# A change to a kernel

A Trainium2 kernel in raw Bass. Each change is traced through the code before it is run; then its result is given, and at the end why.

## The kernel

This version passes the check below. Parts that the changes do not touch are left out, as marked.

~~~python
from contextlib import ExitStack
import numpy as np
import concourse.bass as bass
from concourse import mybir
ALU = mybir.AluOpType
ACT = mybir.ActivationFunctionType
AX = mybir.AxisListType
F32 = mybir.dt.float32
BF16 = mybir.dt.bfloat16
I32 = mybir.dt.int32
U32 = mybir.dt.uint32
P = 128
H = 16
HD = P // H
HG = 4
NG = H // HG
E = 8
TOP = 2
EPS = 1e-5
SCALE = float(HD) ** -0.5
TWO_ONES = float(np.array([0x3F803F80], np.uint32).view(np.float32)[0])
MASKED = -1e30
TERM = [(0, 0), (0, 1), (0, 2), (1, 0), (1, 1), (2, 0)]
TERMS = len(TERM)
ROWS = TERMS * HD
SHIFT = P - 2
SPREAD = 4
NPRE, NRSTD, NRES, NSPLIT = 4, 4, 14, 3
STACK_DMAS = TERMS
NTOP, NPLACE = 6, 7
def need(eng, sem, value):
    if isinstance(value, int) and value <= 0:
        return
    eng.wait_ge(sem, value)
def build(nc, x_in, w_qk, w_v, w_o, b_qk, b_v, b_o, ln1, ln2, gate_w, gate_b, e_w1, e_b1, e_w2, e_b2, out):
    B, T, D = x_in.shape
    assert D == P and T == 2 * P and B % 2 == 0 and B >= 10
    L, _, _, DFF = e_w1.shape
    FC = DFF // P
    NT = B * 2
    MAXJ = B
    JOBS = TOP * B + E
    REG = (MAXJ + 1) * T
    pe, act, dve, pool, sp = nc.tensor, nc.scalar, nc.vector, nc.gpsimd, nc.sync
    with ExitStack() as ctx:
        def sb(name, shape, dt=F32):
            return ctx.enter_context(nc.sbuf_tensor(name, shape, dt))
        def sem(name):
            return ctx.enter_context(nc.semaphore(name))
        bank = [ctx.enter_context(nc.psum_tensor(f"bank{i}", [P, 512], F32)) for i in range(8)]
        max_bank, exp_bank = bank[0:2], bank[2:4]
        pv_bank, pre_bank, mid_bank, post_bank = bank[4:8]
        v_bank, lg_bank = mid_bank[:, T:2 * T], post_bank[:, T:T + 2 * E]
        rank_bank, sum_bank = post_bank[:, T + 4 * E:T + 6 * E], post_bank[:, T + 6 * E:T + 7 * E]
        fold_bank = [pv_bank[:, n * P:(n + 1) * P] for n in range(3)]
        x_all = sb("x_all", [P, NT, P])
        f_all = sb("f_all", [P, NT, P])
        hT_all = sb("hT_all", [P, NT * P])
        wqk_s = sb("wqk_s", [P, 3, 2, P])
        wv_s = sb("wv_s", [P, 3, P])
        wo_s = sb("wo_s", [P, 3, P])
        bqk_s = sb("bqk_s", [P, 3, 2])
        bv_s = sb("bv_s", [P, 3, P])
        bo_s = sb("bo_s", [P, 3, P])
        ln1_s = sb("ln1_s", [P, 3, 2])
        ln2_s = sb("ln2_s", [P, L, 2])
        gw_s = sb("gw_s", [P, L, E])
        gb_s = sb("gb_s", [P, L, E])
        w1_s = sb("w1_s", [P, E, DFF])
        w2_s = sb("w2_s", [P, E, FC, P])
        b1_s = sb("b1_s", [P, L, E, FC])
        ident = sb("ident", [P, P])
        identb = sb("identb", [P, P], BF16)
        maskneg = sb("maskneg", [P, HG, P], BF16)
        ones = sb("ones", [P, P])
        power = sb("power", [P, 2])
        iota_e = sb("iota_e", [P, E])
        pre_st = sb("pre_st", [P, 2, 6])
        pre_mv = sb("pre_mv", [P, 2, 2, 2])
        pre_r = sb("pre_r", [P, 2, 2])
        xn = sb("xn", [P, 2, 2, P])
        xT = sb("xT", [P, 2, T])
        qkf = sb("qkf", [P, 2, T])
        rest = sb("rest", [P, 2, T])
        parts = sb("parts", [P, 2, 2, 3, T], BF16)
        stack = sb("stack", [P, 2, H, 2, T], BF16)
        vaug = sb("vaug", [P, 2, 2, H, 32])
        negm = sb("negm", [P, 2, 2, HG])
        mparts = sb("mparts", [P, 2, 2, 2, HG], BF16)
        mT = sb("mT", [2 * HG, 2, T], BF16)
        prob1 = sb("prob1", [P, 2, HG, P])
        prob0 = sb("prob0", [P, 2, HG, T])
        oT = sb("oT", [P, 2, NG, T])
        rden = sb("rden", [P, 2, H])
        on = sb("on", [P, 2, 2, P])
        onT = sb("onT", [P, 2, T])
        att = sb("att", [P, 2, 2, P])
        post_st = sb("post_st", [P, 2, 6])
        post_mv = sb("post_mv", [P, 2, 2, 2])
        post_r = sb("post_r", [P, 2, 2])
        st2 = sb("st2", [P, 2, 6])
        mv2 = sb("mv2", [P, 2, 2, 2])
        r2 = sb("r2", [P, 2, 2])
        hn = sb("hn", [P, 2, 2, P])
# ... lines 105 to 117 left out
        before = sb("before", [P, P], BF16)
# ... lines 119 to 134 left out
        tb = prob1[:, 0].rearrange("p h q -> p (h q)")
        assert max(JOBS * E, NT * TOP * E) <= HG * P
        nj, js = sb("nj", [P, E]), sb("js", [P, E])
        total = sb("total", [P, 1])
# ... lines 139 to 149 left out
        x_routed = nc.dram_tensor("x_routed", [E * REG + T, P], F32, kind="Internal").ap()
        y_routed = nc.dram_tensor("y_routed", [JOBS * T, P], F32, kind="Internal").ap()
        const_ok, waited = sem("const_ok"), sem("waited")
        vconst_ok, qstack_ok, kstack_ok = sem("vconst_ok"), sem("qstack_ok"), sem("kstack_ok")
        x_first, x_rest = sem("x_first"), sem("x_rest")
# ... lines 155 to 161 left out
        row_dma = [sem("row_dma0"), sem("row_dma1")]
        max_ps, max_done, negmax = sem("max_ps"), sem("max_done"), sem("negmax")
        maxT_ps, mT_sb = sem("maxT_ps"), sem("mT_sb")
        sT_ps, exp_done, sel_done, pv_ps, ot_sb = sem("sT_ps"), sem("exp_done"), sem("sel_done"), sem("pv_ps"), sem("ot_sb")
# ... lines 166 to 181 left out
        SMALL, LATER = 5 * 16, 7 * 16
# ... lines 183 to 185 left out
            def __init__(self, v, par, phase):
                self.v, self.par, self.phase = v, par, phase
                self.b = v - phase * B
        def item(step, d):
            n, par, phase, lo, hi = step
            if isinstance(n, int):
                v = n + d
                return Item(v, v % 2, v // B) if lo <= v < hi else None
            return Item(n + d, (par + d) % 2, phase)
        def step_phase(step):
            n, par, phase, lo, hi = step
            return 2 if lo == 2 * B else 1
        def group(step, k, lag):
            d, g = divmod(k - lag, NG)
            return item(step, d), g
        def run_steps(eng, slot, lo, hi):
            def peeled(a, b):
                for n in range(a, b):
                    for k in range(NG):
                        slot((n, n % 2, None, lo, hi), k)
            at = lo - (3 if hi == 3 * B else 2)
            for phase in range(lo // B, hi // B):
                first, last = phase * B + (6 if phase == 1 else 4), phase * B + B - (4 if phase == 2 else 2)
                peeled(at, first)
                with eng.Fori(first, last - 1, 2) as n:
                    for d in range(2):
                        for k in range(NG):
                            slot((n + d, d, phase, lo, hi), k)
                at = last
            peeled(at, hi + (6 if hi == 2 * B else 3))
        def behind(slot, step, then):
            def both(at, k):
                slot(at, k)
                n = (at[0] - step) * NG + k if isinstance(at[0], int) else -1
                if 0 <= n < len(then):
                    then[n]()
            return both
        def alone(eng):
            eng.sem_inc(waited, 1)
        def unit(i, g, u):
            return 12 * i.v + 3 * g + u + 1
        def stack_ready(i):
            return 8 * STACK_DMAS * (i.v + (2 if i.par == 0 else 1))
        def rows_ready(i, g):
            return 32 * i.v + 16 * (g // 2 + 1)
        def pe_max(i, g, u):
            p0 = HG * g
            if g == 0 and u == 0:
                pe.wait_ge(stack_dma[i.par], stack_ready(i))
            need(pe, max_done, unit(i, g, u) - 2)
            bk = max_bank[(g + u) % 2]
            q, k = stack[0:SHIFT, i.par, :, 0], stack[0:SHIFT, i.par, :, 1]
            if u == 0:
                o = bk[:].rearrange("p (h k) -> p h k", h=HG)
                nc.tensor.matmul(o, identb[:], maskneg[:], start=True, stop=False, skip_group_check=True)
                for h in range(HG):
                    m = nc.tensor.matmul(o[:, h], q[:, p0 + h, 0:P], k[:, p0 + h, 0:P],
                                         start=False, stop=True, skip_group_check=True)
            else:
                o = bk[:].rearrange("p (h k) -> p h k", h=2)
                nc.tensor.matmul(o[:, :, P:T], identb[:], maskneg[:, 0:2], start=True, stop=False,
                                 skip_group_check=True)
                for h in range(2):
                    hh = p0 + 2 * (u - 1) + h
                    m = nc.tensor.matmul(o[:, h], q[:, hh, P:T], k[:, hh, :],
                                         start=False, stop=True, skip_group_check=True)
            m.then_inc(max_ps, 1)
        def pe_scores(i, g, u):
            p0 = HG * g
            if u == 0:
                pe.wait_ge(row_dma[g % 2], rows_ready(i, g))
            need(pe, exp_done, unit(i, g, u) - 2)
            bk = exp_bank[(g + u) % 2]
            q, k = stack[:, i.par, :, 0], stack[:, i.par, :, 1]
            if u == 0:
                for h in range(HG):
                    m = nc.tensor.matmul(bk[:, h * P:(h + 1) * P], k[:, p0 + h, P:T], q[:, p0 + h, P:T],
                                         start=True, stop=True)
            else:
                for h in range(2):
                    hh = p0 + 2 * (u - 1) + h
                    m = nc.tensor.matmul(bk[:, h * T:(h + 1) * T], k[:, hh, 0:P], q[:, hh, :],
                                         start=True, stop=True)
            m.then_inc(sT_ps, 1)
        def pe_values(i, g):
            G = 4 * i.v + g
            need(pe, v_sb, i.v + 1)
            pe.wait_ge(sel_done, 2 * G + 2)
            need(pe, ot_sb, G)
            for kb in range(2):
                for h in range(HG):
                    o = pv_bank[32 * h:32 * h + 32, kb * P:T]
                    w = vaug[:, i.par, kb, HG * g + h]
                    m = nc.tensor.matmul(o, w, (prob0, prob1)[kb][:, g % 2, h], start=kb == 0, stop=kb == 1,
                                         skip_group_check=True)
            m.then_inc(pv_ps, 1)
        def pe_max_T(i, g):
            G = 4 * i.v + g
            pe.wait_ge(negmax, 2 * G + 2)
            need(pe, mT_sb, G)
            o = mid_bank[0:2 * HG, 0:P].bitcast(BF16)
            for qb in range(2):
                m = nc.tensor.transpose(o[:, qb * P:(qb + 1) * P],
                                        mparts[:, g % 2, qb].rearrange("p a h -> p (a h)"), identb[:])
            m.then_inc(maxT_ps, 1)
        def pe_xT(i):
            pe.wait_ge(xn_ok, 2 * i.v + 2)
            need(pe, qkf_sb, 4 * i.v)
            for j in range(2):
                m = nc.tensor.transpose(pre_bank[:, j * P:(j + 1) * P], xn[:, i.par, j], ident[:])
            m.then_inc(xT_ps, 1)
        def pe_qk(i):
            pe.wait_ge(xT_sb, i.v + 1)
            if i.v - 4 >= B if isinstance(i.v, int) else i.phase > 0:
                pe.wait_ge(hT_sb, i.v - 4 - B + 1)
            for t in range(2):
                m = nc.tensor.matmul(pre_bank[:, t * T:(t + 1) * T], wqk_s[:, i.phase, t], xT[:, i.par],
                                     start=True, stop=True)
            m.then_inc(qk_ps, 1)
        def pe_v(i):
            for j in range(2):
                m = nc.tensor.matmul(v_bank[:, j * P:(j + 1) * P], xT[:, i.par, j * P:(j + 1) * P],
                                     wv_s[:, i.phase], start=True, stop=True)
            m.then_inc(v_ps, 1)
        def pe_o1(i, qb):
            if qb == 0:
                pe.wait_ge(ot_sb, 4 * i.v + 4)
                need(pe, res, NRES * (i.v - 1) + 1)
            else:
                pe.wait_ge(attn_n, 4 * i.v + 2)
            for g in range(NG):
                m = nc.tensor.transpose(post_bank[:, g * P:(g + 1) * P], oT[:, i.par, g, qb * P:(qb + 1) * P],
                                        ident[:])
            m.then_inc(o1_ps, 1)
        def pe_o2(i):
            pe.wait_ge(attn_n, 4 * i.v + 4)
            for qb in range(2):
                m = nc.tensor.transpose(post_bank[:, qb * P:(qb + 1) * P], on[:, i.par, qb], ident[:])
            m.then_inc(o2_ps, 1)
        def pe_o3(i):
            pe.wait_ge(onT_sb, i.v + 1)
            for qb in range(2):
                m = nc.tensor.matmul(post_bank[:, qb * P:(qb + 1) * P], onT[:, i.par, qb * P:(qb + 1) * P],
                                     wo_s[:, i.phase], start=True, stop=True)
            m.then_inc(o3_ps, 1)
        def pe_hT(i):
            pe.wait_ge(res, NRES * i.v + NRES)
            end = (2 if i.v < 2 * B else 3) * B if isinstance(i.v, int) else None
            pe.wait_ge(qkf_sb, 4 * (min(i.v + 4, end) if end else i.v + 4))
            for j in range(2):
                m = nc.tensor.transpose(pre_bank[:, T + j * P:T + (j + 1) * P], hn[:, i.par, j], ident[:])
            m.then_inc(hT_ps, 1)
        def pe_logits(i):
            pe.wait_ge(hT_sb, i.v - B + 1)
            need(pe, lg_sb, i.v - B)
            for j in range(2):
                m = nc.tensor.matmul(lg_bank[:, j * E:(j + 1) * E], hT[:, i.par, j * P:(j + 1) * P],
                                     gw_s[:, 0], start=True, stop=True)
            m.then_inc(lg_ps, 1)
        def pe_rank(i):
            u = i.v - B
            pe.wait_ge(placed, NPLACE * u + 2)
            a = either[:].rearrange("p t e -> p (t e)")
            nc.tensor.matmul(rank_bank, before[:], a, start=True, stop=False, skip_group_check=True)
            nc.tensor.matmul(rank_bank[:, E:2 * E], onesb[:], either[:, 0], start=False, stop=True,
                             skip_group_check=True)
            nc.tensor.matmul(sum_bank, onesb[:], either[:, 0], start=True, stop=False, skip_group_check=True)
            nc.tensor.matmul(sum_bank, onesb[:], either[:, 1], start=False, stop=True,
                             skip_group_check=True).then_inc(rank_ps, 1)
        def pe_slot(step, k):
            first = item(step, -4)
# ... lines 357 to 408 left out
        def act_exp(i, g, u):
            act.wait_ge(sT_ps, unit(i, g, u))
            if u == 0:
                need(act, pv_ps, 4 * i.v + g - 1)
            bk = exp_bank[(g + u) % 2]
            if u == 0:
                o, s = prob1[:, g % 2].rearrange("p h q -> p (h q)"), bk[:]
            else:
                o, s = prob0[:, g % 2, 2 * u - 2:2 * u].rearrange("p h q -> p (h q)"), bk[:]
            nc.scalar.activation(o, s, ACT.Exp, scale=SCALE).then_inc(exp_done, 1)
        def act_oT(i, g):
            act.wait_ge(pv_ps, 4 * i.v + g + 1)
            if g == 0:
                need(act, o1_ps, 2 * (i.v - 2) + 2)
            nc.scalar.copy(oT[:, i.par, g], pv_bank[:, 0:T]).then_inc(ot_sb, 1)
        def act_mT(i, g):
            act.wait_ge(maxT_ps, 4 * i.v + g + 1)
            need(act, row_dma[g % 2], rows_ready(i, g) - 16)
            nc.scalar.copy(mT[:, g % 2], mid_bank[0:2 * HG, 0:P].bitcast(BF16)).then_inc(mT_sb, 1)
        def act_qk(i, t):
            if t == 0:
                act.wait_ge(qk_ps, i.v + 1)
                need(act, split, NSPLIT * (i.v - 1) + 1)
                need(act, stack_dma[i.par], stack_ready(i) - 16 * STACK_DMAS)
            for o in (qkf[:, t], parts[:, i.par, t, 0]):
                nc.scalar.activation(o, pre_bank[:, t * T:(t + 1) * T], ACT.Identity,
                                     bias=bqk_s[:, i.phase, t:t + 1]).then_inc(qkf_sb, 1)
        def act_values(i):
            act.wait_ge(v_ps, i.v + 1)
            need(act, pv_ps, 4 * (i.v - 2) + 4)
            if isinstance(i.v, int) and i.v == 0:
                act.wait_ge(kstack_ok, 2)
            nc.scalar.copy(vaug[:, i.par].rearrange("p j h c -> p (j h) c")[:, :, 0:HD],
                           v_bank.rearrange("p (s d) -> p s d", d=HD)).then_inc(v_sb, 1)
        def pe_fold_T():
            pe.wait_ge(later_ld, LATER)
            for n in range(3):
                m = nc.tensor.transpose(fold_bank[n], bv_s[:, n], ident[:])
            m.then_inc(fold_ps, 1)
        def act_fold():
            act.wait_ge(fold_ps, 1)
            for n in range(3):
                nc.scalar.copy(bvT[:, n], fold_bank[n]).then_inc(fold_sb, 1)
        def pe_fold():
            pe.wait_ge(fold_sb, 3)
            for n in range(3):
                m = nc.tensor.matmul(fold_bank[n], bvT[:, n], wo_s[:, n], start=True, stop=True)
            m.then_inc(fold_ps, 1)
        def dve_fold():
            dve.wait_ge(fold_ps, 2)
            for n in range(3):
                nc.vector.tensor_tensor(bo_s[:, n], fold_bank[n], bo_s[:, n], ALU.add).then_inc(bo_ok, 1)
        def act_part(i):
            act.wait_ge(split, NSPLIT * i.v + 1)
            nc.scalar.copy(parts[:, i.par, :, 1], rest[:]).then_inc(split, 1)
        def act_slot(step, k):
# ... lines 465 to 479 left out
                act_part(nxt)
            if k == 0 and older:
                act.wait_ge(o2_ps, older.v + 1)
                need(act, o3_ps, older.v - 1)
                nc.scalar.copy(onT[:, older.par], post_bank[:, 0:T]).then_inc(onT_sb, 1)
            if k == 3 and older and older.phase > 0:
                act.wait_ge(hT_ps, older.v - B + 1)
                if older.phase == 1:
                    need(act, lg_ps, older.v - B - 1)
                    rows = hT[:, older.par]
                else:
                    rows = hT_all[:, bass.ds(older.b * T, T)]
                nc.scalar.activation(rows, pre_bank[:, T:2 * T], ACT.Identity,
                                     scale=ln2_s[:, older.phase - 1, 0:1], bias=ln2_s[:, older.phase - 1, 1:2])\
                  .then_inc(hT_sb, 1)
            if ie:
                act_exp(ie, ge, 2)
            if k == 0 and nxt:
                act_qk(nxt, 1)
            if k == 3 and nxt2:
                act.wait_ge(xT_ps, nxt2.v + 1)
                need(act, v_ps, nxt2.v - 1)
                nc.scalar.activation(xT[:, nxt2.par], pre_bank[:, 0:T], ACT.Identity,
                                     scale=ln1_s[:, nxt2.phase, 0:1], bias=ln1_s[:, nxt2.phase, 1:2])\
                  .then_inc(xT_sb, 1)
        def dve_reduce(i, g, u):
            dve.wait_ge(max_ps, unit(i, g, u))
            if u == 0:
                need(dve, negmax, 2 * (4 * i.v + g) - 2)
            bk = max_bank[(g + u) % 2]
            if u == 0:
                o, s = negm[:, g % 2, 0], bk[:].rearrange("p (h k) -> p h k", h=HG)
            else:
                o, s = negm[:, g % 2, 1, 2 * u - 2:2 * u], bk[:].rearrange("p (h k) -> p h k", h=2)
            nc.vector.tensor_reduce(o, s, AX.X, ALU.max, negate=True).then_inc(max_done, 1)
        def dve_split_max(i, g):
            G = 4 * i.v + g
            dve.wait_ge(max_done, unit(i, g, 2))
            need(dve, maxT_ps, G - 1)
            nc.vector.tensor_copy(mparts[:, g % 2, :, 0], negm[:, g % 2]).then_inc(negmax, 1)
            dve.wait_ge(negmax, 2 * G + 1)
            nc.vector.tensor_tensor(mparts[:, g % 2, :, 1], negm[:, g % 2], mparts[:, g % 2, :, 0],
                                    ALU.subtract).then_inc(negmax, 1)
        def dve_norm(i, qb):
            dve.wait_ge(o1_ps, 2 * i.v + qb + 1)
            o = post_bank[:].rearrange("p (h c) -> p h c", c=32)
            need(dve, o2_ps, i.v - 1)
            nc.vector.reciprocal(rden[:, qb], o[:, :, HD]).then_inc(attn_n, 1)
            dve.wait_ge(attn_n, 4 * i.v + 2 * qb + 1)
            nc.vector.tensor_tensor(on[:, i.par, qb].rearrange("p (h d) -> p h d", d=HD), o[:, :, 0:HD],
                                    rden[:, qb].unsqueeze(2).to_broadcast([P, H, HD]),
                                    ALU.mult).then_inc(attn_n, 1)
        def dve_stats(src, st, s, base):
            need(dve, s, base)
            alone(dve)
            for j in range(2):
                nc.vector.bn_stats(st[:, j], src[j]).then_inc(s, 1)
        def dve_moments(st, mv, s, base):
            dve.wait_ge(s, base + 2)
            alone(dve)
            for j in range(2):
                nc.vector.bn_aggr(mv[:, j], st[:, j]).then_inc(s, 1)
        def tiles(t, i):
            return [t[:, bass.ds(2 * i.b + j, 1), :].rearrange("p a d -> p (a d)") for j in range(2)]
        def pair(t, i):
            return t[:, bass.ds(2 * i.b, 2), :]
        def dve_normal(dst, src, mv, r, s, last=1):
            for j in range(2):
                nc.vector.tensor_scalar(dst[j], src[j], mv[:, j, 0:1], r[:, j:j + 1],
                                        ALU.subtract, ALU.mult).then_inc(s, last if j else 1)
        def dve_residual(i):
            base = NRES * i.v
            dve.wait_ge(o3_ps, i.v + 1)
            nc.vector.tensor_tensor(att[:, i.par], post_bank[:, 0:T].rearrange("p (j d) -> p j d", j=2),
                                    bo_s[:, i.phase:i.phase + 1].to_broadcast([P, 2, P]),
                                    ALU.add).then_inc(res, 1)
            if i.phase > 0:
                dve.wait_ge(res, base + 1)
                nc.vector.tensor_tensor(pair(f_all, i), pair(f_all, i), att[:, i.par], ALU.add).then_inc(res, 1)
        def summed(i):
            return NRES * i.v + (2 if i.phase > 0 else 1)
        def dve_residual_stats(i):
            src = tiles(f_all, i) if i.phase > 0 else [att[:, i.par, j] for j in range(2)]
            dve_stats(src, post_st, res, summed(i))
        def dve_residual_moments(i):
            need(dve, post_rstd, NRSTD * (i.v - 2) + 2)
            dve_moments(post_st, post_mv[:, i.par], res, summed(i))
        def dve_normalise(i):
            dve.wait_ge(post_rstd, NRSTD * i.v + (2 if i.phase == 0 else NRSTD))
            if i.phase > 0:
                need(dve, hT_ps, i.v - B - 1)
                if i.phase == 1:
                    need(dve, hk_sb, i.v - B - 1)
                dve_normal([hn[:, i.par, j] for j in range(2)], tiles(f_all, i), post_mv[:, i.par],
                           post_r[:, i.par], res, NRES - 7)
            else:
                att_j = [att[:, i.par, j] for j in range(2)]
                dve_normal(att_j, att_j, post_mv[:, i.par], post_r[:, i.par], res)
        def dve_x(i):
            dve.wait_ge(res, NRES * i.v + 7)
            nc.vector.tensor_tensor(pair(x_all, i), pair(x_all, i), att[:, i.par], ALU.add).then_inc(res, 1)
        def dve_f(i):
            dve.wait_ge(post_rstd, NRSTD * i.v + NRSTD)
            dve_normal(tiles(f_all, i), tiles(x_all, i), mv2[:, i.par], r2[:, i.par], res)
        def dve_logits(i):
            dve.wait_ge(lg_ps, i.v - B + 1)
            need(dve, top, NTOP * (i.v - B))
            nc.vector.tensor_tensor(lgt[:], lg_bank.rearrange("p (j e) -> p j e", j=2),
                                    gb_s[:, 0:1].to_broadcast([P, 2, E]), ALU.add).then_inc(lg_sb, 1)
        def dve_top(i, piece):
            u = i.v - B
            at = NTOP * u
            if piece == 0:
                dve.wait_ge(lg_sb, u + 1)
                need(dve, top, at)
                alone(dve)
                for j in range(2):
                    nc.vector.max(out=mx[:, j], in_=lgt[:, j]).then_inc(top, 1)
            elif piece == 1:
                dve.wait_ge(top, at + 2)
                alone(dve)
                for j in range(2):
                    nc.vector.max_index(out=mi[:, j], in_max=mx[:, j], in_values=lgt[:, j]).then_inc(top, 1)
                gap = gap_all[:, bass.ds(2 * i.b, 2)]
                nc.vector.tensor_tensor(gap, mx[:, :, 1], mx[:, :, 0], ALU.subtract).then_inc(top, 1)
            else:
                dve.wait_ge(top, at + 4)
                alone(dve)
                nc.vector.tensor_copy(expert_all[:, bass.ds(2 * i.b, 2)], mi[:, :, 0:TOP]).then_inc(top, 1)
        def dve_place(i, piece):
            u = i.v - B
            at = NPLACE * u
            expert = expert_all[:, bass.ds(2 * i.b, 2)]
            place = place_all[:, bass.ds(2 * i.b, 2)]
# ... lines 614 to 622 left out
            elif piece == 1:
                dve.wait_ge(placed, at + 1)
                need(dve, rank_ps, u)
                nc.vector.tensor_tensor(either[:], onehot[:, :, 0], onehot[:, :, 1], ALU.add).then_inc(placed, 1)
            elif piece == 2:
                dve.wait_ge(rank_ps, u + 1)
                nc.vector.tensor_tensor(places[:], rank_bank.rearrange("p (t e) -> p t e", t=2),
                                        counts[:].unsqueeze(1).to_broadcast([P, 2, E]), ALU.add)\
                  .then_inc(placed, 1)
                dve.wait_ge(placed, at + 3)
                nc.vector.tensor_tensor(counts[:], sum_bank, counts[:], ALU.add).then_inc(placed, 1)
            elif piece == 3:
                dve.wait_ge(placed, at + 4)
                for t in range(2):
                    m = nc.vector.tensor_tensor(picked[:, t], onehot[:, t],
                                                places[:, t:t + 1].to_broadcast([P, TOP, E]), ALU.mult)
                m.then_inc(placed, 1)
            elif piece == 4:
                dve.wait_ge(placed, at + 5)
                nc.vector.tensor_reduce(place, picked[:], AX.X, ALU.add).then_inc(placed, 1)
            else:
                dve.wait_ge(placed, at + 6)
                need(dve, x_sent[i.par], sent(i) - 16 * 2 * TOP)
                nc.vector.scalar_tensor_tensor(out=x_at[:, i.par], in0=expert, scalar=float(REG), in1=place,
                                               op0=ALU.mult, op1=ALU.add).then_inc(placed, 1)
        def sent(i):
            return 8 * 2 * TOP * (i.v - B + (2 if i.par == 0 else 1))
        def dve_combine(i, rank):
            u = i.v - 2 * B
            if rank == 0:
                dve.wait_ge(y_fetch[i.par], fetched(i))
            else:
                dve.wait_ge(combined, 4 * u + 2)
            for t, f in enumerate(tiles(f_all, i)):
                nc.vector.scalar_tensor_tensor(out=f, in0=y_got[:, i.par, t, rank],
                                               scalar=weight_all[:, bass.ds(2 * i.b + t, 1), rank], in1=f,
                                               op0=ALU.mult, op1=ALU.add).then_inc(combined, 1)
        def fetched(i):
            return 8 * 2 * TOP * (i.v - 2 * B + (2 if i.par == 0 else 1))
        def dve_mean(i):
            dve.wait_ge(hT_sb, i.v - B + 1)
            nc.vector.tensor_reduce(hmean[:, bass.ds(i.b, 1)], hT_all[:, bass.ds(i.b * T, T)], AX.X,
                                    ALU.add).then_inc(lg_sb, 1)
        def dve_input(i):
            if i.phase == 0:
                dve.wait_ge(*((x_first, 16) if isinstance(i.v, int) and i.v < 4 else (x_rest, 16)))
            elif i.phase == 1:
                dve.wait_ge(res, NRES * (i.v - B) + NRES)
            else:
                dve.wait_ge(combined, 4 * (i.v - 2 * B) + 4)
            return tiles(x_all if i.phase == 0 else f_all, i)
        def dve_slot(step, k):
# ... lines 675 to 737 left out
            if k == 3 and older and older.phase == 0:
                need(dve, post_rstd, NRSTD * (older.v - 2) + 4)
                dve_moments(st2, mv2[:, older.par], res, NRES * older.v + 8)
        def pool_rstd(mv, r, s, base, last=1):
            alone(pool)
            nc.gpsimd.tensor_scalar(r, mv[:, :, 1], EPS, None, ALU.add).then_inc(s, 1)
            pool.wait_ge(s, base + 1)
            nc.gpsimd.tensor_tensor(r, r, power[:], ALU.pow).then_inc(s, last)
        def pool_select(i, g, u):
            pool.wait_ge(exp_done, unit(i, g, 2 * u))
            alone(pool)
            t = prob1[:, g % 2] if u == 0 else prob0[:, g % 2, :, 0:P]
            nc.gpsimd.affine_select(out=t, in_=t, compare_op=ALU.is_ge, fill=0.0, base=0,
                                    pattern=[[0, HG], [1, P]], channel_multiplier=-1).then_inc(sel_done, 1)
        def pool_rest(i):
            base = NSPLIT * i.v
            pool.wait_ge(qkf_sb, 4 * i.v + 4)
            need(pool, split, base)
            alone(pool)
            nc.gpsimd.tensor_tensor(rest[:], qkf[:], parts[:, i.par, :, 0], ALU.subtract).then_inc(split, 1)
        def pool_part(i):
            pool.wait_ge(split, NSPLIT * i.v + 2)
            alone(pool)
            nc.gpsimd.tensor_tensor(parts[:, i.par, :, 2], rest[:], parts[:, i.par, :, 1],
                                    ALU.subtract).then_inc(split, 1)
        def pool_send(i, n):
            t, rank = divmod(n, TOP)
            if n == 0:
                pool.wait_ge(placed, NPLACE * (i.v - B) + NPLACE)
                pool.wait_ge(hk_sb, i.v - B + 1)
                alone(pool)
            nc.gpsimd.indirect_dma_start(
                x_routed, bass.IndirectOffsetOnAxis(ap=x_at[:, i.par, t, rank:rank + 1], axis=0),
                hk[:, i.par, t], None).then_inc(x_sent[i.par], 16)
        def pool_fetch(i, n):
            u = i.v - 2 * B
            t, rank = divmod(n, TOP)
            if n == 0:
# ... lines 776 to 781 left out
                alone(pool)
                nc.gpsimd.tensor_copy(y_at[:, i.par], y_at_all[:, bass.ds(2 * i.b, 2)]).then_inc(fetch_at, 1)
                pool.wait_ge(fetch_at, u + 1)
                alone(pool)
# ... lines 786 to 789 left out
        def pool_slot(step, k):
# ... lines 791 to 817 left out
            if k == 3 and oldest and oldest.phase == 1:
                pool.wait_ge(res, NRES * oldest.v + NRES)
                need(pool, x_sent[oldest.par], sent(oldest) - 16 * 2 * TOP)
                alone(pool)
                nc.gpsimd.tensor_copy(hk[:, oldest.par], hn[:, oldest.par]).then_inc(hk_sb, 1)
        def term_rows(t):
            first = t % SPREAD + (t // SPREAD) * SPREAD * HD
            return slice(first, first + SPREAD * (HD - 1) + 1, SPREAD)
        def sp_stack(i, terms):
            if 0 in terms:
                sp.wait_ge(split, NSPLIT * i.v + NSPLIT)
                need(sp, sT_ps, 12 * (i.v - 2) + 12)
                alone(sp)
            qk = parts[:, i.par].rearrange("p w a t -> p (w a) t")
            for t in terms:
                a, b = TERM[t]
                sp.dma_start(stack[term_rows(t), i.par].rearrange("p h w t -> p (h w) t"),
                             qk[:, a:b + 4:b + 3 - a]).then_inc(stack_dma[i.par], 16)
# ... lines 836 to 852 left out
        RUNS = [(0, 2 * B), (2 * B, 3 * B)]
        CHOSEN, G0 = 12, 15
        NTABLE_JOBS, NTABLE = 18, 26
        def dve_tables():
            n = [0]
            def step(ins):
                n[0] += 1
                ins.then_inc(table, 1)
                dve.wait_ge(table, n[0])
            def view(shape):
                size = int(np.prod(shape[1:]))
                names = "abc"[:len(shape) - 1]
                spec = "p (" + " ".join(names) + ") -> p " + " ".join(names)
                return tb[:, 0:size].rearrange(spec, **dict(zip(names[1:], shape[2:])))
# ... lines 867 to 910 left out
        def act_gap():
            act.wait_ge(top, NTOP * B)
            nc.scalar.activation(gap_all[:], gap_all[:], ACT.Exp).then_inc(gate_a, 1)
        def dve_gate():
            n = [0]
            N = B
# ... lines 917 to 925 left out
            def step(ins):
                n[0] += 1
                ins.then_inc(gate_v, 1)
                dve.wait_ge(gate_v, n[0])
            def wide(i):
                return gsm[:, i, 0:N].unsqueeze(2).to_broadcast([P, N, E])
# ... lines 932 to 953 left out
        def act_gate():
            act.wait_ge(gate_v, CHOSEN - 1)
            N = B
            nc.scalar.activation(gsm[:, 5, 0:N], gsm[:, 4, 0:N], ACT.Exp).then_inc(gate_a, 1)
        def pe_gate():
            pe.wait_ge(gate_p, 1)
            nc.tensor.matmul(pre_bank[:, 0:B * E], ones[:], gtmp[:, 0, 0:B].rearrange("p b e -> p (b e)"),
                             start=True, stop=True).then_inc(gate_p, 1)
        def pe_hidden(j, par, rows):
            pe.wait_ge(w1_got, j + 1)
            need(pe, gelu_done, FC * (j - 1))
            for c in range(FC):
                m = nc.tensor.matmul(bank[2 * par + c // 2][:, (c % 2) * T:(c % 2 + 1) * T],
                                     w1_job[:, par, c * P:(c + 1) * P], rows, start=True, stop=True)
                if c % 2:
                    m.then_inc(h_ps, 1)
        def pe_output(j, par):
            pe.wait_ge(w2_got, j + 1)
            pe.wait_ge(gelu_done, FC * j + FC)
            need(pe, acc, 2 * (j - 1))
            for t in range(2):
                for c in range(FC):
                    m = nc.tensor.matmul(bank[4 + par][:, t * P:(t + 1) * P],
                                         hid[:, par, c, t * P:(t + 1) * P], w2_job[:, par, c],
                                         start=(c == 0), stop=(c == FC - 1))
            m.then_inc(y_ps, 1)
        def act_gelu(j, par):
            need(act, y_ps, j - 1)
            act.wait_ge(b1_got, j + 1)
            for c in range(FC):
                if c % 2 == 0:
                    act.wait_ge(h_ps, 2 * j + c // 2 + 1)
                nc.scalar.activation(hid[:, par, c], bank[2 * par + c // 2][:, (c % 2) * T:(c % 2 + 1) * T],
                                     ACT.Gelu, bias=b1_job[:, par, c:c + 1]).then_inc(gelu_done, 1)
        def pool_w1(j, par, table_entry):
            e = nc.gpsimd.value_load(table_entry, min_val=0, max_val=E - 1)
            need(pool, h_ps, 2 * j - 2)
            alone(pool)
            nc.gpsimd.tensor_copy(w1_job[:, par:par + 1], w1_s[:, bass.ds(e, 1)]).then_inc(w1_got, 1)
        def dve_w2(layer, j, par, e):
            need(dve, y_ps, j - 1)
            need(dve, acc if layer == 0 else bias_add,
                 2 * j - 2 if layer == 0 else j - 1 - JOBS)
            alone(dve)
            nc.vector.tensor_copy(w2_job[:, par:par + 1], w2_s[:, bass.ds(e, 1)])
            nc.vector.tensor_copy(b2_job[:, par:par + 1], b2_all[:, bass.ds(e, 1)]).then_inc(w2_got, 1)
        def dve_b1(layer, j, par, e):
            need(dve, gelu_done, FC * (j - 1))
            alone(dve)
            nc.vector.tensor_copy(b1_job[:, par:par + 1], b1_s[:, layer, bass.ds(e, 1)]).then_inc(b1_got, 1)
        def expert_of(table_entry):
            return nc.vector.value_load(table_entry, min_val=0, max_val=E - 1)
        def run_jobs(eng, body, ahead=2):
            for j in range(2):
                body(j, j)
            with eng.Fori(2, JOBS - ahead - 1, 2) as j:
                for par in range(2):
                    body(j + par, par)
            for j in range(JOBS - ahead, JOBS):
                body(j, j % 2)
        def ahead(j, d):
            return not isinstance(j, int) or j + d < JOBS
        def times(j, par):
            return 8 * (j + (2 if par == 0 else 1))
        def pe_jobs():
            def rows_T(j, par):
                pe.wait_ge(x_got[par], times(j, par))
                need(pe, xjT_sb, j - 1)
                for t in range(2):
                    m = nc.tensor.transpose(bank[6 + par][:, t * P:(t + 1) * P], xj[:, par, t], ident[:])
                m.then_inc(xjT_ps, 1)
            def hidden(j, par):
                pe.wait_ge(xjT_sb, j + 1)
                pe_hidden(j, par, xjT[:, par])
            def body(j, par):
                if ahead(j, 2):
                    rows_T(j + 2, par)
                if ahead(j, 1):
                    hidden(j + 1, 1 - par)
                pe_output(j, par)
# ... lines 1034 to 1038 left out
        def act_jobs():
            def rows_T(j, par):
                act.wait_ge(xjT_ps, j + 1)
                need(act, h_ps, 2 * j - 2)
                nc.scalar.activation(xjT[:, par], bank[6 + par][:, 0:T], ACT.Identity,
                                     scale=ln2_s[:, 0, 0:1], bias=ln2_s[:, 0, 1:2]).then_inc(xjT_sb, 1)
            def body(j, par):
                if ahead(j, 2):
                    rows_T(j + 2, par)
                if ahead(j, 1):
                    act_gelu(j + 1, 1 - par)
# ... lines 1050 to 1053 left out
        def entry(table, j):
            return table[0:1, j:j + 1] if isinstance(j, int) else table[0:1, bass.ds(j, 1)]
        def pool_jobs():
            def body(j, par):
                if ahead(j, 2):
                    pool_w1(j + 2, par, entry(job_e, j + 2))
            pool.wait_ge(expert_ld[0], 32 * E)
            pool.wait_ge(table, NTABLE_JOBS)
            for j in range(2):
                pool_w1(j, j, entry(job_e, j))
            run_jobs(pool, body)
        def dve_jobs():
            def body(j, par):
                if ahead(j, 2):
                    e = expert_of(entry(job_e, j + 2))
                    dve_b1(0, j + 2, par, e)
                dve.wait_ge(y_ps, j + 1)
                need(dve, y_sent[par], times(j, par) - 16)
                nc.vector.tensor_tensor(yj[:, par], bank[4 + par][:, 0:T].rearrange("p (t d) -> p t d", t=2),
                                        b2_job[:, par:par + 1].to_broadcast([P, 2, P]),
                                        ALU.add).then_inc(acc, 2)
                if ahead(j, 2):
                    dve_w2(0, j + 2, par, e)
# ... lines 1077 to 1082 left out
        def pads(eng, experts):
            for e in experts:
                row = eng.value_load(pad_row[0:1, e:e + 1], min_val=0, max_val=E * REG - T)
                eng.dma_start(x_routed[bass.ds(row, T)].rearrange("(t p) d -> p t d", p=P), zeros[:])\
                   .then_inc(pad_dma, 16)
        def sp_jobs():
            def load(j, par):
                row = nc.sync.value_load(entry(job_row, j), min_val=0, max_val=E * REG)
                need(sp, xjT_ps, j - 1)
                alone(sp)
                sp.dma_start(xj[:, par], x_routed[bass.ds(row, T)].rearrange("(t p) d -> p t d", p=P))\
                  .then_inc(x_got[par], 16)
            def body(j, par):
                if ahead(j, 4):
                    load(j + 4, par)
                sp.wait_ge(acc, 2 * j + 2)
                alone(sp)
                at = bass.ds(j * T, T)
                sp.dma_start(y_routed[at].rearrange("(t p) d -> p t d", p=P), yj[:, par]).then_inc(y_sent[par], 16)
            sp.wait_ge(table, NTABLE_JOBS)
            pads(sp, range(0, E // 2))
# ... lines 1104 to 1111 left out
            def rows(b):
                return hT_all[:, bass.ds(b * T, T)]
            def body(b, last):
                j = JOBS + TOP * b
                pe_hidden(j + 1, 1, rows(b))
                pe_output(j, 0)
                if not last:
                    pe_hidden(j + 2, 0, rows(b + 1))
                pe_output(j + 1, 1)
# ... lines 1121 to 1126 left out
        def act_experts():
            def body(b):
                for r in range(TOP):
                    act_gelu(JOBS + TOP * b + r, r)
                if not isinstance(b, int) or b > 0:
                    act_final(b - 1)
            body(0)
            body(1)
            with act.Fori(2, B) as b:
                body(b)
            act_final(B - 1)
        def dve_final_stats(u):
            need(dve, fin_v, 4 * u)
            alone(dve)
            for j in range(2):
                f = f_all[:, bass.ds(2 * u + j, 1), :].rearrange("p a d -> p (a d)")
                nc.vector.bn_stats(st2[:, j], f).then_inc(fin_v, 1)
        def dve_final_moments(u):
            dve.wait_ge(fin_v, 4 * u + 2)
            need(dve, fin_p, u)
            alone(dve)
            for j in range(2):
                nc.vector.bn_aggr(mv2[:, 0, j], st2[:, j]).then_inc(fin_v, 1)
        def dve_final_scale(u):
            need(dve, fin_n, 2 * u)
            dve.wait_ge(fin_q, 2 * u + 2)
            nc.vector.scalar_tensor_tensor(out=r2[:, 1], in0=mv2[:, 0, :, 0], scalar=-1.0, in1=r2[:, 0],
                                           op0=ALU.mult, op1=ALU.mult).then_inc(fin_p, 1)
        def pool_final(u):
            pool.wait_ge(fin_v, 4 * u + 4)
            need(pool, fin_n, 2 * u)
            pool_rstd(mv2[:, 0], r2[:, 0], fin_q, 2 * u)
        def act_final(u):
            act.wait_ge(fin_p, u + 1)
            need(act, fin_x, u)
            alone(act)
            for j in range(2):
                f = f_all[:, bass.ds(2 * u + j, 1), :].rearrange("p a d -> p (a d)")
                nc.scalar.activation(hn[:, 0, j], f, ACT.Identity, scale=r2[:, 0, j:j + 1],
                                     bias=r2[:, 1, j:j + 1]).then_inc(fin_n, 1)
        def dve_final_x(u):
            dve.wait_ge(fin_n, 2 * u + 2)
            x = x_all[:, bass.ds(2 * u, 2), :]
            nc.vector.tensor_tensor(x, x, hn[:, 0], ALU.add).then_inc(fin_x, 1)
# ... lines 1171 to 1173 left out
            def body(b):
                for r in range(TOP):
                    pool_w1(JOBS + TOP * b + r, r, entry(chosen[:, r], b))
                if not isinstance(b, int) or b > 1:
                    pool_final(b - 2)
# ... lines 1179 to 1184 left out
        def dve_experts():
# ... lines 1186 to 1217 left out
            for r in range(TOP):
                e = expert_of(chosen[0:1, r, 0:1])
                dve_b1(1, JOBS + r, r, e)
                dve_w2(1, JOBS + r, r, e)
            body(0, False)
            body(1, False)
            with dve.Fori(2, B - 1) as b:
                body(b, False)
            body(B - 1, True)
            dve.wait_ge(acc, 2 * (JOBS + TOP * B))
            for step in (dve_final_stats, dve_final_moments, dve_final_scale, dve_final_x):
                step(B - 1)
        @block.sync
        def _(_):
# ... lines 1232 to 1237 left out
              .then_inc(zeros_dma, 16)
            def filled():
                sp.wait_ge(qstack_ok, 1)
                sp.wait_ge(kstack_ok, 3)
            run_steps(sp, behind(sp_slot, -1, [filled]), *RUNS[0])
            sp_jobs()
            run_steps(sp, sp_slot, *RUNS[1])
            with sp.Fori(0, B) as b:
                sp.wait_ge(fin_x, b + 1)
                alone(sp)
                sp.dma_start(out_dram[:, bass.ds(2 * b, 2), :], x_all[:, bass.ds(2 * b, 2), :]).then_inc(out_dma, 16)
            sp.wait_ge(out_dma, 16 * B)
        @block.gpsimd
        def _(_):
            nc.gpsimd.memset(ident[:], 0.0).then_inc(const_ok, 1)
            nc.gpsimd.memset(maskneg[:], 0.0).then_inc(const_ok, 1)
            nc.gpsimd.memset(power[:], -0.5).then_inc(const_ok, 1)
            nc.gpsimd.memset(before[:], 1.0).then_inc(const_ok, 1)
            nc.gpsimd.memset(earlier[:], 1.0).then_inc(const_ok, 1)
            nc.gpsimd.iota(iota_j[:], pattern=[[1, JOBS]], base=0, channel_multiplier=0,
                           allow_small_or_imprecise_dtypes=True).then_inc(const_ok, 1)
            nc.gpsimd.iota(iota_e[:], pattern=[[1, E]], base=0, channel_multiplier=0,
                           allow_small_or_imprecise_dtypes=True).then_inc(const_ok, 1)
            pool.wait_ge(const_ok, 7)
            nc.gpsimd.affine_select(out=before[:], in_=before[:], compare_op=ALU.is_gt, fill=0.0, base=0,
                                    pattern=[[1, P]], channel_multiplier=-1).then_inc(const_ok, 1)
            nc.gpsimd.affine_select(out=earlier[:], in_=earlier[:], compare_op=ALU.is_gt, fill=0.0, base=0,
                                    pattern=[[1, E], [-1, E]], channel_multiplier=0).then_inc(const_ok, 1)
            nc.gpsimd.affine_select(out=ident[:], in_=ident[:], compare_op=ALU.not_equal, fill=1.0, base=0,
                                    pattern=[[-1, P]], channel_multiplier=1).then_inc(const_ok, 1)
            nc.gpsimd.affine_select(out=maskneg[:], in_=maskneg[:], compare_op=ALU.is_ge, fill=MASKED, base=0,
                                    pattern=[[0, HG], [-1, P]], channel_multiplier=1).then_inc(const_ok, 1)
            pool.wait_ge(const_ok, 11)
            nc.gpsimd.tensor_copy(identb[:], ident[:]).then_inc(const_ok, 1)
            def fill():
                nc.gpsimd.memset(stack[:, :, :, 0].bitcast(F32), 0.0).then_inc(qstack_ok, 1)
            run_steps(pool, behind(pool_slot, -1, [fill]), *RUNS[0])
            pool_jobs()
            run_steps(pool, pool_slot, *RUNS[1])
            pool_experts()
        @block.scalar
        def _(_):
            act.dma_start(bqk_s[:], b_qk).then_inc(small_ld, 16)
            act.dma_start(bv_s[:], b_v.partition_broadcast(P)).then_inc(small_ld, 16)
            for t, d in ((bo_s, b_o), (gb_s, gate_b), (b2_all, e_b2[:, 0])):
                act.dma_start(t[:], d.partition_broadcast(P)).then_inc(later_ld, 16)
            for t, d in ((wo_s, w_o), (ln2_s, ln2), (gw_s, gate_w), (b1_s, e_b1)):
                act.dma_start(t[:], d).then_inc(later_ld, 16)
            act.wait_ge(small_ld, SMALL)
            def load_experts(l):
                def piece(n):
                    e, which = divmod(n, 2)
                    if which == 0:
                        act.dma_start(w1_s[:, e], e_w1[l, e]).then_inc(expert_ld[l], 16)
                    else:
                        act.dma_start(w2_s[:, e], e_w2[l, e].rearrange("(c p) d -> p c d", p=P))\
                           .then_inc(expert_ld[l], 16)
                return [lambda n=n: piece(n) for n in range(2 * E)]
            first, *others = load_experts(0)
            def loaded():
                act.wait_ge(later_ld, LATER)
                act_fold()
                first()
# ... lines 1301 to 1312 left out
        def _(_):
            def fill():
                nc.vector.memset(vaug[:], 0.0).then_inc(kstack_ok, 1)
                dve.wait_ge(kstack_ok, 1)
                nc.vector.memset(vaug[:, :, :, :, HD:HD + 1], 1.0).then_inc(kstack_ok, 1)
                nc.vector.memset(stack[:, :, :, 1].bitcast(F32), TWO_ONES).then_inc(kstack_ok, 1)
# ... lines 1319 to 1322 left out
            dve.wait_ge(small_ld, SMALL)
            dve.wait_ge(const_ok, 12)
            def loaded():
                fill()
                dve.wait_ge(later_ld, LATER)
            def nothing():
                pass
            def folded():
                dve.wait_ge(bo_ok, 3)
# ... lines 1332 to 1336 left out
            dve_experts()
        @block.tensor
        def _(_):
            pe.wait_ge(const_ok, 12)
            pe.wait_ge(vconst_ok, 4)
            pe.wait_ge(small_ld, SMALL)
            run_steps(pe, behind(pe_slot, 0, [pe_fold_T, pe_fold, lambda: pe.wait_ge(bo_ok, 3)]), *RUNS[0])
            pe_jobs()
            run_steps(pe, pe_slot, *RUNS[1])
            pe_gate()
            pe_experts()
def kernel(**inputs):
# ... lines 1349 to 1354 left out
    def by_feature(w):
        return w.reshape(-1, H, HD).transpose(0, 2, 1).reshape(w.shape)
    def rows(vectors):
        return np.stack(vectors)
    def columns(vectors):
        return np.stack(vectors, axis=-1)
# ... lines 1361 to 1384 left out
    args = [nc.dram_tensor(k, v.shape, mybir.dt.from_np(v.dtype), kind="ExternalInput").ap()
            for k, v in arrays.items()]
    out = nc.dram_tensor("out", x.shape, F32, kind="ExternalOutput").ap()
# ... lines 1388 to 1391 left out
~~~

## The check

Each version is built for the chip and then run in the instruction-level simulator with its race detector on. The run must end, and the outputs must be finite and agree with the reference within bounds. A version can fail by a data race, a semaphore race, a deadlock, NaN or inf, wrong values, a read of memory that it has not written, or a refusal by the build. The simulator fills memory that was never written with NaN and refuses most reads of bytes that still belong to an earlier tile. The race detector takes semaphore waits and drains, with what follows from them, as order. Queue order serves between TensorE's matmuls and transposes, except in the row-tile case below; on another engine it does not order a compute instruction's write after an earlier compute instruction's read, whatever the distance. It also counts as data races, when nothing orders them, two engines on one PSUM bank and 32-partition quadrant, reads included; two matmuls from different row tiles of one tiling mode into one bank and quadrant; and two Pool instructions in which different Q7 cores both read or both write the same 16 partitions, the cores being counted from each operand's start partition. A wait on an engine's compute instruction covers its earlier compute instructions. Most reads of SBUF or PSUM bytes last written under another tensor's name are refused, padding included.

## Change 1, to the kernel above

~~~diff
--- before.py
+++ after.py
@@ -71,7 +71,8 @@
         b1_s = sb("b1_s", [P, L, E, FC])
         ident = sb("ident", [P, P])
         identb = sb("identb", [P, P], BF16)
-        maskneg = sb("maskneg", [P, HG, P], BF16)
+        maskneg = sb("maskneg", [P, 2, P], BF16)
+        masked = sb("masked", [P, 3, 2 * T], BF16)
         ones = sb("ones", [P, P])
         power = sb("power", [P, 2])
         iota_e = sb("iota_e", [P, E])
@@ -237,18 +238,13 @@
             q, k = stack[0:SHIFT, i.par, :, 0], stack[0:SHIFT, i.par, :, 1]
             if u == 0:
                 o = bk[:].rearrange("p (h k) -> p h k", h=HG)
-                nc.tensor.matmul(o, identb[:], maskneg[:], start=True, stop=False, skip_group_check=True)
                 for h in range(HG):
-                    m = nc.tensor.matmul(o[:, h], q[:, p0 + h, 0:P], k[:, p0 + h, 0:P],
-                                         start=False, stop=True, skip_group_check=True)
+                    m = nc.tensor.matmul(o[:, h], q[:, p0 + h, 0:P], k[:, p0 + h, 0:P], start=True, stop=True)
             else:
                 o = bk[:].rearrange("p (h k) -> p h k", h=2)
-                nc.tensor.matmul(o[:, :, P:T], identb[:], maskneg[:, 0:2], start=True, stop=False,
-                                 skip_group_check=True)
                 for h in range(2):
                     hh = p0 + 2 * (u - 1) + h
-                    m = nc.tensor.matmul(o[:, h], q[:, hh, P:T], k[:, hh, :],
-                                         start=False, stop=True, skip_group_check=True)
+                    m = nc.tensor.matmul(o[:, h], q[:, hh, P:T], k[:, hh, :], start=True, stop=True)
             m.then_inc(max_ps, 1)
         def pe_scores(i, g, u):
             p0 = HG * g
@@ -507,11 +503,16 @@
             if u == 0:
                 need(dve, negmax, 2 * (4 * i.v + g) - 2)
             bk = max_bank[(g + u) % 2]
-            if u == 0:
-                o, s = negm[:, g % 2, 0], bk[:].rearrange("p (h k) -> p h k", h=HG)
-            else:
-                o, s = negm[:, g % 2, 1, 2 * u - 2:2 * u], bk[:].rearrange("p (h k) -> p h k", h=2)
-            nc.vector.tensor_reduce(o, s, AX.X, ALU.max, negate=True).then_inc(max_done, 1)
+            alone(dve)
+            heads, size = (HG, P) if u == 0 else (2, T)
+            mask = maskneg[:].rearrange("p j k -> p (j k)")[:, T - size:T]
+            for h in range(heads):
+                at = h if u == 0 else 2 * u - 2 + h
+                m = nc.vector.tensor_tensor_reduce(
+                    out=masked[:, u, h * size:(h + 1) * size], in0=bk[:, h * size:(h + 1) * size], in1=mask, scale=-1.0,
+                    scalar=-MASKED, op0=ALU.add, op1=ALU.min,
+                    accum_out=negm[:, g % 2, 0 if u == 0 else 1, at:at + 1])
+            m.then_inc(max_done, 1)
         def dve_split_max(i, g):
             G = 4 * i.v + g
             dve.wait_ge(max_done, unit(i, g, 2))
@@ -1265,8 +1266,8 @@
                                     pattern=[[1, E], [-1, E]], channel_multiplier=0).then_inc(const_ok, 1)
             nc.gpsimd.affine_select(out=ident[:], in_=ident[:], compare_op=ALU.not_equal, fill=1.0, base=0,
                                     pattern=[[-1, P]], channel_multiplier=1).then_inc(const_ok, 1)
-            nc.gpsimd.affine_select(out=maskneg[:], in_=maskneg[:], compare_op=ALU.is_ge, fill=MASKED, base=0,
-                                    pattern=[[0, HG], [-1, P]], channel_multiplier=1).then_inc(const_ok, 1)
+            nc.gpsimd.affine_select(out=maskneg[:, 1], in_=maskneg[:, 1], compare_op=ALU.is_ge, fill=MASKED, base=0,
+                                    pattern=[[-1, P]], channel_multiplier=1).then_inc(const_ok, 1)
             pool.wait_ge(const_ok, 11)
             nc.gpsimd.tensor_copy(identb[:], ident[:]).then_inc(const_ok, 1)
             def fill():
~~~

### Trace

1. The hunks, in order.
 (a) `maskneg` shrinks from `[P, HG, P]` to `[P, 2, P]` BF16; new `masked` is `[P, 3, 2 * T]` BF16.
 (b) `pe_max`: both mask matmuls go; each score matmul becomes its own `start=True, stop=True` group in `max_bank`.
 (c) `dve_reduce`: one `tensor_reduce` becomes 4 (u=0) or 2 (u=1,2) `tensor_tensor_reduce`, reading the bank and `maskneg`, writing `masked[:, u]` and one `negm` column each; `max_done` rises on the last; an `alone(dve)` is added.
 (d) Pool: the `affine_select` now covers only `maskneg[:, 1]`.

2. Space. `maskneg` goes from 4·128·2 = 1024 B to 512 B per partition; `masked` is 3·512·2 = 3072 B. Net growth is 2560 B. Several allocations (lines 105 to 117, 119 to 134 and 139 to 149) and the size of B are left out, so the total cannot be formed.

3. Mask contents. The Pool runs `memset(maskneg[:], 0.0)` and waits `const_ok` 7 before the select, so all 256 columns are zero first. The select keeps where p - k >= 0 and fills -1e30 elsewhere, in columns 128..255. `const_ok` still collects 7 + 4 = 11, then 12 after `identb`. Does the DVE, a new reader, wait for it? Its block prints `dve.wait_ge(const_ok, 12)`, and the twelfth increment follows the Pool's own wait for 11. The select is therefore finished, and the bytes were written under the name `maskneg`.

4. Mask slices. `[:, T - size:T]`: at u=0, size is 128, giving columns 128..255, the causal triangle; this suits query block 0 against key block 0. At u=1 and 2, size is 256, giving zeros for keys 0..127 and the triangle for keys 128..255; this suits query block 1. The old code added the triangle to `o[:, :, P:T]` only, which is the same mask.

5. PE groups. At u=0, four matmuls write columns 0..127, 128..255, 256..383 and 384..511 of one bank, each with `start=True`. The Trainium skill (PSUM) says a first matmul clears written-bits over the whole bank but not data. Could a later start destroy an earlier result? Only a later accumulation onto it would go wrong, and none follows: each group is one matmul. All use 126 rows, hence one full row tile. The removed mask matmul carried no wait; `stack_dma` and `max_done` are waited before it and stay.

6. Bank reuse. Unit n = 12v + 3g + u + 1. For v=0: g=0 gives n=1,2,3 on banks 0,1,0; g=1 gives n=4,5,6 on banks 1,0,1. The bank alternates, and the PE waits `max_done` >= n-2. The DVE increments once per unit still, on the last reduce. Can an earlier reduce of the same unit still be reading? A wait on an engine's compute instruction covers its earlier compute instructions, so no. At n=12 (g=3, u=2) the PE waits for 10, whose bank is (3+0)%2 = 1 and n=12 has (3+2)%2 = 1; the same pattern holds in the last item.

7. Arithmetic. With op0 add, scale -1, op1 min and scalar 1e30, the forms read as accum = min(1e30, min over k of -(s + mask)). This is -max(s + mask), what `negate=True` delivered. Masked elements come to about 1e30, finite in BF16 as well as fp32, so no inf arises. `negm` is F32. If the accumulated value were rounded through the BF16 output, the offset would shift but it enters the scores of a row alike and cancels in the division by the ones column; values stay within the check apart from a small exponent shift. The Trainium skill does not give this instruction's scale and scalar semantics.

8. Columns of `negm`. u=0 writes `[:, g%2, 0, 0..3]`; u=1 gives at = 0, 1 and u=2 gives at = 2, 3 of index 1. All eight are written before `dve_split_max`, which waits `max_done` at `unit(i, g, 2)`.

9. Write after read on `negm`. Group G rewrites the slot read by group G-2's split. At u=0 the DVE waits `negmax` >= 2G - 2 = 2(G-2) + 2, the second split op of G-2. For G=2 this is 2, both ops of G=0. Units u=1,2 come after that wait on the same queue. Closed.

10. New scratch `masked`. Its row u is rewritten by unit n+3. No instruction printed reads it, so only write after write is in question. Unit n+3 waits `max_ps` >= n+3; the PE issued that matmul after waiting `max_done` >= n+1. Unit n was therefore complete. For n=1 and 4: `max_ps` 4 implies `max_done` 2, past unit 1. Within a unit, the heads take disjoint columns, up to 4·128 = 512 or 2·256 = 512, exactly filling 2T.

11. Operand legality. There is one PSUM tensor input and one SBUF input, within the VectorE limit of one PSUM tensor input. An fp32 and a BF16 input already mix in `dve_split_max`; engine arithmetic is fp32 by the Trainium skill (VectorE). The BF16 output goes to SBUF, so the 4-byte PSUM write rule does not apply. Both inputs start at partition 0. The accumulator output is a `[P, 1]` F32 column. Whether the builder accepts min as the reduction is not shown by any printed line.

12. `alone(dve)` increments `waited`. Does anyone wait on `waited`? No printed line does. It comes after both waits, separating them from the reduce, as with `bn_stats`. Extra DVE time can delay the PE but adds no new wait, so no cycle forms. `dve_slot` is partly left out, but its calls are not in the diff.

13. Weighing. No printed line yields a fault. The riskiest new access is the rewrite of `masked[:, u]` three units later with no semaphore of its own; `need(pe, max_done, unit(i, g, u) - 2)` together with `dve.wait_ge(max_ps, unit(i, g, u))` orders it. What remains is an unseen space total and acceptance of the new instruction. The forecast is a pass.

Verdict before the run: it passes the check (chance of passing: 77 in 100).

### Result

The version passed the check. It also gave the right result on a Trainium2 chip.

## Why change 1 passed

A near version failed with a data race:

~~~text
RaceCondition: Single-core race (core 0)
WRITE(masked) without proper synchronization with prior op WRITE(masked) which is DVE instruction #20, but this WRITE is only synchronized with DVE instructions through #19.
Prior Instruction I-6463 : DVE TENSOR_TENSOR_REDUCE_ADD_MIN out=[dt.bfloat16@masked_set:[[256, 128], [1, 128]], dt.float32@negm_set:[[16, 128], [1, 1]]] in=[dt.float32@bank0_set:[[512, 128], [1, 128]], dt.bfloat16@maskneg_set+128:[[256, 128], [1, 128]], 1000000000000000000000000000000, -1] isa_opcode=174 verify=True op_name=TENSOR_TENSOR_REDUCE_ADD_MIN rd1_en=True subdim=0 shape=CustomDveShape.TTSS imm2=0.0 row=1 perf_max=0 stateful=False 
[cut]
~~~

From that version to this one:

~~~diff
--- before.py
+++ after.py
@@ -73,5 +73,5 @@
         identb = sb("identb", [P, P], BF16)
         maskneg = sb("maskneg", [P, 2, P], BF16)
-        masked = sb("masked", [P, T], BF16)
+        masked = sb("masked", [P, 3, 2 * T], BF16)
         ones = sb("ones", [P, P])
         power = sb("power", [P, 2])
@@ -510,5 +510,5 @@
                 at = h if u == 0 else 2 * u - 2 + h
                 m = nc.vector.tensor_tensor_reduce(
-                    out=masked[:, 0:size], in0=bk[:, h * size:(h + 1) * size], in1=mask, scale=-1.0,
+                    out=masked[:, u, h * size:(h + 1) * size], in0=bk[:, h * size:(h + 1) * size], in1=mask, scale=-1.0,
                     scalar=-MASKED, op0=ALU.add, op1=ALU.min,
                     accum_out=negm[:, g % 2, 0 if u == 0 else 1, at:at + 1])
~~~

The easiest place to break is the full-size output that each `tensor_tensor_reduce` must write. No printed line reads `masked`, but its writes still need an order between them. The rule that decides it comes from the message: two writes to the same bytes on the Vector queue are a race unless synchronized, so queue order alone did not serve.

In the near version every head wrote `masked[:, 0:size]`. The message names a prior write of 128 columns that reads bank0 and `maskneg_set+128`, with `negm` at offset 0. That is `u` = 0, head 0 of a group with even `g`. The later write is not printed; head 1 of the same unit is likely, since nothing waits between heads.

Here `masked[:, u, h * size:(h + 1) * size]` gives every head its own columns (4·128 = 2·256 = 512), and each `u` its own row. A row is rewritten three units later. Unit n+3 waits `max_ps` at n+3, and its matmul came after `need(pe, max_done, unit(i, g, u) - 2)`, which is n+1. The check states that a wait on an engine's compute instruction covers its earlier compute instructions, so unit n's writes are covered.

The bank stays guarded by the same `max_done` wait, and `negm` by the `negmax` wait.

The trace in hindsight. The forecast was right, and by the real cause: step 10 decided it, finding separate columns within a unit and the `max_done` to `max_ps` chain between units n and n+3. Recounted, its example holds: unit 4 waits `max_ps` at 4, whose matmul waited `max_done` at 2, past unit 1.

The pass settles the doubts of steps 2, 7 and 11: space sufficed, the builder took the min reduction, and the scale and scalar form gave values within bounds. Step 2 could not form the total because allocations are left out. Step 12 left `dve_slot` unseen.

To carry over. When a reduction is replaced by a Vector instruction that also writes a full-size scratch output, check that output for write after write between back-to-back instructions, and trace the semaphore chain to the next reuse of the same columns, even if nothing reads them.
